# A change to a kernel

A Trainium2 kernel in raw Bass. Each change is traced through the code before it is run; then its result is given, and at the end why.

## The inputs

The reference program's inputs, by name, type and shape:

~~~text
x: float32 [8, 128, 256]
ctx_2048: float32 [8, 128, 256]
mask_BxS2_bk0: bool [8, 128]
L0_xattn_W_qkv: float32 [768, 256]
L0_xattn_W_o: float32 [256, 256]
L0_xattn_beta_q: float32 []
L0_xattn_beta_k: float32 []
L0_xattn_gate: float32 []
L0_xattn_log_tau: float32 []
L0_ffn_gate_w: float32 [256, 8]
L0_ffn_w1: float32 [8, 256, 128]
L0_ffn_b1: float32 [8, 128]
L0_ffn_w2: float32 [8, 128, 256]
L0_ffn_b2: float32 [8, 256]
L0_ffn_shared_w1: float32 [256, 256]
L0_ffn_shared_b1: float32 [256]
L0_ffn_shared_w2: float32 [256, 256]
L0_ffn_shared_b2: float32 [256]
L1_xattn_Wq: float32 [256, 256]
L1_xattn_Wk: float32 [256, 256]
L1_xattn_Wv: float32 [256, 256]
L1_ffn_gate_w: float32 [8, 256]
L1_ffn_w1: float32 [8, 256, 176]
L1_ffn_w3: float32 [8, 256, 176]
L1_ffn_w2: float32 [8, 176, 256]
L1_ffn_sw1: float32 [256, 352]
L1_ffn_sw3: float32 [256, 352]
L1_ffn_sw2: float32 [352, 256]
L2_ffn_router_w: float32 [64, 256]
L2_ffn_gate_up_proj: float32 [64, 128, 256]
L2_ffn_down_proj: float32 [64, 256, 64]
L2_ffn_shared_gate_w: float32 [64, 256]
L2_ffn_shared_up_w: float32 [64, 256]
L2_ffn_shared_down_w: float32 [256, 64]
L2_ffn_shared_expert_gate_w: float32 [1, 256]
L3_xattn_Wh: float32 [2, 128, 128]
L3_xattn_wg_w: float32 [256, 256]
L3_xattn_wo_w: float32 [256, 256]
L3_xattn_gn_gamma: float32 [256]
L3_xattn_gn_beta: float32 [256]
L3_ffn_w_gate: float32 [256, 8]
L3_ffn_w_gate_up: float32 [8, 256, 256]
L3_ffn_w_down: float32 [8, 128, 256]
L3_ffn_w_sh_gate_up: float32 [256, 1024]
L3_ffn_w_sh_down: float32 [512, 256]
~~~

## The kernel

This version passes the check below. Parts that the changes do not touch are left out, as marked.

~~~python
from contextlib import ExitStack
import concourse.bass as bass
from concourse import mybir
F32 = mybir.dt.float32
F32R = mybir.dt.float32r
F16 = mybir.dt.float16
BF16 = mybir.dt.bfloat16
I32 = mybir.dt.int32
U8 = mybir.dt.uint8
ALU = mybir.AluOpType
ACT = mybir.ActivationFunctionType
AX = mybir.AxisListType
# ... lines 13 to 15 left out
B = 8
T = B * P
PAIRS = B // 2
# ... lines 19 to 56 left out
SCHEDULE1 = {
    "raw": {2: 8, 3: 10}, "raw_copy": {2: 12, 3: 14}, "squares": {2: 10, 3: 12},
    "scale": {1: 13}, "rows": {4: 14, 5: 14, 6: 14, 7: 15},
    "high": {2: 0, 3: 5, 4: 18, 5: 19, 6: 21, 7: 24},
    "low": {1: 0, 2: 1, 3: 4, 4: 16, 5: 17, 6: 19, 7: 22},
    "turn": {1: 0, 2: 3, 3: 5, 4: 16, 5: 18, 6: 20, 7: 23},
# ... lines 63 to 79 left out
def program(nc, x_in, ctx_t, ctx_n, mask_in, small_in, coef_in, b2_in, gamma_in, beta_in,
            decay_in, ident_in, w_in, gates, out, blocks=8):
    with ExitStack() as ctx:
# ... lines 83 to 235 left out
        def norms_before(block):
            return PAIRS * (block + (1 if block > 6 else 0))
# ... lines 238 to 297 left out
        def _(pool):
# ... lines 299 to 305 left out
            def norm(block):
                for p in range(PAIRS):
                    power(block, p)
# ... lines 309 to 330 left out
            norm(0)
# ... lines 332 to 349 left out
            if blocks > 2:
                norm(2)
# ... lines 352 to 376 left out
            if blocks > 4:
                norm(4)
            if blocks > 5:
                norm(5)
                every_chunk(pool, 2, gate)
            if blocks > 6:
                norm(6)
# ... lines 384 to 392 left out
            if blocks > 7:
                norm(7)
                every_chunk(pool, 3, gate)
        @block_.tensor
        def _(pe):
# ... lines 398 to 418 left out
            def turn(q, bank):
                pe.wait_ge(xn_ready, q + 1)
                for k in range(K):
                    for t in range(2):
                        at_ = k * D + t * P
                        last = pe.transpose(ps[:, bank, at_:at_ + P], xn[:, (2 * q + t) % 4, k * P:(k + 1) * P], ident[:, :])
                last.then_inc(xt_ps, 1)
            def norm(block):
                for p in range(PAIRS):
                    turn(norms_before(block) + p, 4 + p)
# ... lines 429 to 444 left out
            def queries(r):
                pe.wait_ge(xl_ready, norms_before(2) + (r + 1 if r < 2 else PAIRS))
                if r == 3:
                    pe.wait_ge(qk_sq, B + r)
                for t in range(2):
                    last = product(ps[:, 4 + min(r, 2), t * D:(t + 1) * D], x_tile(2 * r + t), weight(4))
                last.then_inc(qk_ps, 1)
            def stacks(z, bank):
                pe.wait_ge(st_lo, z + 1)
                for g in range(GROUPS1):
                    part = stk[:, z % 2, 4 * g:4 * g + 4, :, :].rearrange("p j r d -> p (j r d)")
                    last = pe.transpose(ps16[:, bank, g * P:(g + 1) * P], part, ident16[:, :])
                last.then_inc(qt_ps, 1)
            def keys_values(b):
                if b % 4 >= 2:
                    pe.wait_ge(qk_sq, b - 1)
                    pe.wait_ge(r1_ready, b - 1)
                elif b >= 4:
                    pe.wait_ge(qt_ready, b - 1)
                product(ps[:, 2 + b % 2, 0:D], ctx_tile(b), weight(2)).then_inc(qk_ps, 1)
                product(ps[:, 2 + b % 2, D:2 * D], ctx_tile(b), weight(3)).then_inc(v_ps, 1)
            def key_stacks(z):
                if z % 4 < 2:
                    pe.wait_ge(qk_sq, z + 3)
                    pe.wait_ge(r1_ready, z + 3)
                else:
                    pe.wait_ge(qt_ready, z - 1)
                stacks(z, key_bank(z))
            def last_keys():
                for h in range(2):
                    for s in range(2):
                        parts = ((g_h, ch), (g_h, cl), (g_l, ch))
                        for m, (a, b_) in enumerate(parts):
                            last = pe.matmul(ps[:, 2 * h + s, :], a[:, h, :], b_[:, h, s * HALF:(s + 1) * HALF],
                                             start=m == 0, stop=m == 2)
                        last.then_inc(pre_ps, 1)
            def last_values(b):
                if b < 4:
                    pe.wait_ge(pre_lo, 6 + b)
                else:
                    pe.wait_ge(pre_hi, 14 + b - 4)
                for h in range(2):
                    t = slice(b * P, (b + 1) * P)
                    wh = slice(WH_AT + (h - 1) * P, WH_AT + (h + 1) * P)
                    for m, (a, w) in enumerate(((ch, sw_h), (ch, sw_l), (cl, sw_h))):
                        last = pe.matmul(ps[:, b % 4, h * D:(h + 1) * D], a[:, h, t], w[:, wh],
                                         start=m == 0, stop=m == 2)
                last.then_inc(pre_ps, 1)
            def attend0():
                norm(0)
                keys0()
                pe.wait_ge(pre_lo, 4)
                def scores(p):
                    for b in (2 * p, 2 * p + 1):
                        pe.wait_ge(xl_ready, p + 1)
                        if b >= 2:
                            pe.wait_ge(sc_read, b - 1)
                        product(ps[:, b % 2, 0:D], x_tile(b),
                                lambda k: (mk_h[:, k, p * D:(p + 1) * D], mk_l[:, k, p * D:(p + 1) * D])).then_inc(sc_ps, 1)
                scores(0)
                pe.wait_ge(xl_ready, PAIRS)
                values0()
                pe.wait_ge(small_lo, 2)
                keys_values(0)
                keys_values(1)
                pe.wait_ge(const_ready, 3)
                for p in range(PAIRS):
                    if p + 1 < PAIRS:
                        scores(p + 1)
                    if p:
                        keys_values(2 * p)
                        keys_values(2 * p + 1)
                    pe.wait_ge(pre_hi, 8)
                    if p == PAIRS - 1 and blocks > 1:
                        pe.wait_ge(xl_ready, norms_before(1) + 1)
                    for b in (2 * p, 2 * p + 1):
                        pe.wait_ge(ep_ready, b + 1)
                        pe.transpose(ps[:, 4 + (p + 1) % PAIRS, (b % 2) * P:(b % 2 + 1) * P], ep[:, b % 2, :],
                                     ident[:, :]).then_inc(ept_ps, 1)
                    if p == 0:
                        pe.wait_ge(pre_lo, 5)
                    for b in (2 * p, 2 * p + 1):
                        pe.wait_ge(ept_ready, b + 1)
                        pe.matmul(ps[:, 4 + p, (b % 2) * D:(b % 2 + 1) * D], ept[:, b % 2, :], vw0[:, b, :],
# ... lines 529 to 536 stand in the diff
            def attend2():
                nb = norms_before(4)
                norm(4)
                def scores(p):
                    pe.wait_ge(xl_ready, nb + p + 1)
                    pe.wait_ge(sc_read, B + p)
                    for t in range(2):
                        last = product(ps[:, t, 0:D], x_tile(2 * p + t),
                                       lambda k: (ch[:, k, p * D:(p + 1) * D], cl[:, k, p * D:(p + 1) * D]))
                    last.then_inc(sc_ps, 1)
                scores(0)
                for p in range(PAIRS):
                    if p + 1 < PAIRS:
                        scores(p + 1)
                    if p == 0:
                        pe.wait_ge(ld_n, 16)
                    pe.wait_ge(ex_ready, B + 2 * p + 2)
                    if p >= 2:
                        pe.wait_ge(ept_ready, B + 2 * p - 2)
                    for t in range(2):
                        last = pe.transpose(ps[:, 2 + p % 2, t * P:(t + 1) * P], ex[:, t, :], ident[:, :])
                    last.then_inc(ept_ps, 2)
                    pe.wait_ge(ept_ready, B + 2 * p + 2)
                    for t in range(2):
                        last = pe.matmul(ps[:, 4 + p, t * D:(t + 1) * D], ept[:, t, :], cn[:, 2 * p + t, :],
                                         start=True, stop=True)
# ... lines 563 to 570 stand in the diff
                if g:
                    pe.wait_ge(s_ready, after(i, 2 * (g - 1) + h + 1, 4))
                    pe.wait_ge(t_ready, after(i, 2 * (g - 1) + h + 1, 4))
                for m in range(2 if f.up else 1):
                    def w(k):
                        a = m * D + k * P
                        return wup_h[:, g % 2, a:a + P], wup_l[:, g % 2, a:a + P]
                    last = product(ps[:, 2 * h + m, :], w, x_half(h))
                last.then_inc(up_ps, 1)
            def down(n, c, i):
                f, g = FFN[n], FFN[n].base + c
                pe.wait_ge(wdn_lo, after(i, g + 1, 2))
                if c == 0:
                    pe.wait_ge(gt_ready, 2 * n + 2)
                for b in range(B):
                    if b % 4 == 0:
                        pe.wait_ge(tl_ready, after(i, 2 * g + b // 4 + 1, 4))
                    dst = ps[:, 4 + b // 2, (b % 2) * D:(b % 2 + 1) * D]
                    t = slice(b * P, (b + 1) * P)
                    parts = ((th, wdn_h), (th, wdn_l), (tl, wdn_h))
                    for m, (a, w) in enumerate(parts):
                        last = pe.matmul(dst, a[:, g % 2, t], w[:, g % 2, :],
                                         start=c == 0 and i is None and b % 2 == 0 and m == 0,
                                         stop=c == f.chunks - 1 and m == 2, skip_group_check=True)
                    if c == f.chunks - 1 and b in (1, 3, 5):
                        last.then_inc(y_ps, 1)
# ... lines 597 to 604 stand in the diff
                        pe.wait_ge(o1_read, 2 * B)
                    gate_w = lambda k: (sw_h[:, gate_cols(n, k)], sw_l[:, gate_cols(n, k)])
                    product(ps[0:f.gate_rows, 4 + 2 * h, :], gate_w, x_half(h)).then_inc(lt_ps, 1)
                def logit_rows(h):
                    pe.wait_ge(lt_ready, 2 * n + h + 1)
                    for t in range(4):
                        last = pe.transpose(ps[:, 5 + 2 * h, t * LP:t * LP + f.gate_rows],
                                            lgt[0:f.gate_rows, h, t * P:(t + 1) * P],
                                            ident[0:f.gate_rows, 0:f.gate_rows])
                    last.then_inc(lg_ps, 1)
                def gate_cols_(h):
                    pe.wait_ge(gw_ready, 2 * n + h + 1)
                    for t in range(4):
                        last = pe.transpose(ps[0:f.gate_rows, 4 + 2 * h, t * P:(t + 1) * P],
# ... lines 619 to 624 stand in the diff
                up(n, 0, None, 1)
                logit_rows(1)
                if n == 0:
                    for z in (4, 5, 6):
                        key_stacks(z)
                gate_cols_(0)
                if n == 0:
                    key_stacks(7)
                gate_cols_(1)
                def chunk(n, c, i):
                    if c:
                        up(n, c, i, 0)
                        up(n, c, i, 1)
                        down(n, c - 1, i)
                every_chunk(pe, n, chunk)
                if n == 0:
                    for b in range(B):
                        pe.matmul(ps[:, 4 + b // 2, (b % 2) * D:(b % 2 + 1) * D], gt[0:f.experts + 1, b * P:(b + 1) * P],
                                  b2[:, :], start=False, stop=False, skip_group_check=True)
                down(n, f.chunks - 1, None)
            def scores1(u):
                b, s, j = u // 8, (u // 4) % 2, u % 4
                if j == 0:
                    pe.wait_ge(qt_ready, B + b + 1)
                if u >= 4:
                    pe.wait_ge(e1_ready, u - 3)
                r = slice(32 * j, 32 * j + 32)
                for g in range(4):
                    last = pe.matmul(ps[:, j, g * P:(g + 1) * P], kst[r, b, 4 * s + g, :], qst[r, b % 4, 4 * s + g, :],
                                     start=True, stop=True)
                last.then_inc(s1_ps, 1)
            def mix1(u):
                b, s, j = u // 8, (u // 4) % 2, u % 4
                pe.wait_ge(el_ready, u + 1)
                if j == 0 and b:
                    pe.wait_ge(o1_read, 2 * b + s - 1)
                for g in range(4):
                    head = 4 * (4 * s + g) + j
                    at_ = (head - 16 * s) * VW
                    for m, e in enumerate((eh, el)):
                        last = pe.matmul(ps[:, 4 + s, at_:at_ + VW], e[:, j, g * P:(g + 1) * P], vp[:, b, head, :],
                                         start=j == 0 and g == 0 and m == 0, stop=True, skip_group_check=True)
                last.then_inc(o1_ps, 1)
            def attend1():
                nb = norms_before(2)
                last_keys()
                turn(nb, 4)
                turn(nb + 1, 5)
                last_values(0)
                last_values(1)
                queries(0)
                turn(nb + 2, 6)
                last_values(2)
                last_values(3)
                queries(1)
                turn(nb + 3, 7)
                for b in range(4, B):
                    last_values(b)
                def turn_stack(b):
                    if b:
                        pe.wait_ge(qt_ready, B + b)
                    stacks(B + b, 7)
                pe.wait_ge(xl_ready, nb + PAIRS)
                turn_stack(0)
                pe.wait_ge(pre_hi, 21)
                for u in range(4):
                    scores1(u)
                mine = {"raw": queries, "turn": turn_stack}
                if blocks > 3:
                    mine["xturn"] = lambda p: turn(norms_before(3) + p, 6)
                for u in range(8 * B):
                    if u + 4 < 8 * B:
                        scores1(u + 4)
                    mix1(u)
# ... lines 699 to 706 stand in the diff
                            last = pe.matmul(ps[:, h, 0:2 * P], w[:, h, b * P:(b + 1) * P],
                                             xs[:, h, b, :, :].rearrange("p r t -> p (r t)"),
                                             start=b == 0 and m == 0, stop=b == B - 1 and m == 1, skip_group_check=True)
                    if b == B - 1:
                        last.then_inc(a_ps, 1)
                    if b >= 2:
                        pe.wait_ge(wr_ready, b - 1)
                    product(ps[:, 2 + b % 2, 0:D], x_tile(b), weight(5)).then_inc(wg_ps, 1)
                for s in range(2):
                    for h in range(2):
                        pe.wait_ge(a_ready, h + 1)
                        pe.matmul(ps[:, 4 + 2 * s + h, :], at[:, h, :],
                                  vw[:, h, 4 * s:4 * s + 4, :].rearrange("p b e -> p (b e)"),
                                  start=True, stop=True).then_inc(o_ps, 1)
                for i in range(PAIRS + 3):
                    if i < PAIRS:
                        q = nb + PAIRS + i
                        if i >= 2:
                            pe.wait_ge(xl_ready, q - 1)
                        turn(q, i % 2)
                    if 1 <= i <= PAIRS:
                        p = i - 1
                        pe.wait_ge(xl_ready, nb + PAIRS + p + 1)
                        pe.wait_ge(ya_ready, 4 * (p // 2) + 4)
# ... lines 731 to 737 stand in the diff
            if blocks > 1:
                experts(0)
            if blocks > 2:
                attend1()
            if blocks > 3:
                experts(1)
            if blocks > 4:
                attend2()
            if blocks > 5:
                experts(2)
            if blocks > 6:
                retain()
            if blocks > 7:
                experts(3)
        @block_.scalar
        def _(act):
            def high(q, p, bank):
                act.wait_ge(xt_ps, q + 1)
                act.activation(xs[:, :, 2 * p:2 * p + 2, 0, :],
                               ps[:, bank, :].rearrange("p (k t c) -> p k t c", k=K, t=2), ACT.Copy).then_inc(xh_ready, 1)
            def norm(block):
                for p in range(PAIRS):
                    high(norms_before(block) + p, p, 4 + p)
            def split_up(n, c, i):
                f, g = FFN[n], FFN[n].base + c
                act.wait_ge(w_loaded[g % 2], after(i, 16 * (g // 2 + 1), 16))
                if g >= 2:
                    act.wait_ge(up_ps, after(i, 2 * (g - 1), 4))
                act.activation(wup_h[:, g % 2, 0:f.width - D], wraw[:, g % 2, 0:f.width - D], ACT.Copy).then_inc(wup_hi, 1)
            def split_down(n, c, i):
                f, g = FFN[n], FFN[n].base + c
                act.wait_ge(w_loaded[g % 2], after(i, 16 * (g // 2 + 1), 16))
                if g >= 2:
                    act.wait_ge(dn_ps, after(i, g - 1, 2))
                act.activation(wdn_h[:, g % 2, :], wraw[:, g % 2, f.width - D:f.width], ACT.Copy).then_inc(wdn_hi, 1)
            def gate_rows_load(n, c, i):
                f = FFN[n]
                if c < f.plain or c >= f.chunks:
                    return
                slot, j = gated(n, c) % 2, gated(n, c)
                if j >= 2:
                    g0 = f.base + c - 2 if c - 2 >= f.plain else FFN[n - 1].base + FFN[n - 1].chunks - (2 - (c - f.plain))
                    act.wait_ge(t_ready, after(i, 2 * g0 + 2, 4))
                for r, size, e in segments(n, c):
                    if i is None:
                        src = gates[n][e:e + 1, :]
                    else:
                        src = gates[n][bass.ds((4 if n == 2 else 2) * i + e, 1), :]
                    act.dma_start(gb[r:r + size, slot, :], src.broadcast_to([size, T])).then_inc(g_loaded[slot], 16)
            def activate(n, c, i):
                f, g = FFN[n], FFN[n].base + c
                for h in range(2):
                    act.wait_ge(up_ps, after(i, 2 * g + h + 1, 4))
                    if g:
                        act.wait_ge(t_ready, after(i, 2 * (g - 1) + h + 1, 4))
                    bias = 0.0
                    if f.bias:
                        bias = wraw[:, g % 2, f.width:f.width + 1]
                    act.activation(s_act[:, h, :], ps[:, 2 * h, :], f.act, bias=bias).then_inc(s_ready, 1)
            def chunk(n, c, i):
                f, g = FFN[n], FFN[n].base + c
                nxt = (n, c + 1) if c + 1 < f.chunks else (n + 1, 0)
                if c:
                    if g + 1 < CHUNKS:
                        split_up(*nxt, i)
                    activate(n, c, i)
                    if c + 1 == f.plain:
                        act.wait_ge(g_stored, 16 * (n + 1))
                    gate_rows_load(n, c + 1, i)
                if g + 1 < CHUNKS:
                    split_down(*nxt, i)
                for h in range(2):
                    act.wait_ge(t_ready, after(i, 2 * g + h + 1, 4))
# ... lines 811 to 819 stand in the diff
                    stack_high(4)
                    stack_high(5)
                split_up(n, 1, None)
                for h in range(2):
                    act.wait_ge(ld_ready, 2 * n + h + 1)
                    if f.gate_rows > f.experts:
                        act.activation(le[:, h, :, f.experts:f.gate_rows], lg[:, h, :, f.experts:f.gate_rows], ACT.Exp, scale=-1.0)
                    act.activation(le[:, h, :, 0:f.experts], le[:, h, :, 0:f.experts], ACT.Exp).then_inc(le_ready, 1)
                    if n == 0:
                        key_out(4 + h)
                        stack_high(6 + h)
                if n == 0:
                    key_out(6)
                activate(n, 0, None)
                for h in range(2):
                    act.wait_ge(gt_ps, 2 * n + h + 1)
                    act.activation(gt[0:f.gate_rows, h * HALF:(h + 1) * HALF], ps[0:f.gate_rows, 4 + 2 * h, :],
                                   ACT.Copy).then_inc(gt_ready, 1)
                if n == 0:
                    key_out(7)
                act.wait_ge(gt_ready, 2 * n + 2)
                act.dma_start(gates[n], gt[0:f.gate_rows, :]).then_inc(g_stored, 16)
                if f.plain == 0:
                    act.wait_ge(g_stored, 16 * (n + 1))
                    for c in (0, 1):
                        gate_rows_load(n, c, None)
                every_chunk(act, n, chunk)
            def key_out(z):
                stack_out(z, ps16[:, key_bank(z), :], kst[:, z, :, :])
            def exponentials0(p):
                for b in (2 * p, 2 * p + 1):
                    act.wait_ge(negm_ready, b + 1)
                    act.activation(ex[:, b % 2, :], sc[:, b % 2, :], ACT.Exp, bias=negm[:, b % 2:b % 2 + 1]).then_inc(ex_ready, 1)
            def attend0():
                heads = lambda a: a.rearrange("p (n d) -> p n d", d=HD1)
                for p in range(PAIRS):
                    for b in (2 * p, 2 * p + 1):
                        act.wait_ge(v_ps, b + 1)
                        raw(b, ps[:, 2 + b % 2, 0:D])
                        act.activation(vp[:, b, :, 0:HD1], heads(ps[:, 2 + b % 2, D:2 * D]), ACT.Copy).then_inc(v1_ready, 1)
                    act.wait_ge(ept_ps, 2 * p + 2)
                    if p:
                        act.wait_ge(av_ps, 2 * p)
                    act.activation(ept[:, :, :], ps[:, 4 + (p + 1) % PAIRS, 0:2 * P].rearrange("p (t c) -> p t c", t=2),
                                   ACT.Copy).then_inc(ept_ready, 2)
                    for b in (2 * p, 2 * p + 1):
                        act.wait_ge(r1_ready, b + 1)
                        act.activation(vp[:, b, :, HD1:2 * HD1], heads(vres[:, b % 2, 0, :]), ACT.Copy).then_inc(v2_ready, 1)
                    if p and blocks > 1:
# ... lines 869 to 876 stand in the diff
                            stack_high(z)
                            key_out(z - 1)
                        key_out(3)
            def attend2():
                norm(4)
                for p in range(PAIRS):
                    act.wait_ge(negm_ready, B + p + 1)
                    act.wait_ge(ept_ps, B + 2 * p)
                    for t in range(2):
                        b = 2 * p + t
                        act.activation(ex[:, t, :], sc[:, t, :], ACT.Exp, bias=negm[:, t:t + 1],
                                       accum_out=esum[:, b:b + 1]).then_inc(ex_ready, 1)
                    act.wait_ge(ept_ps, B + 2 * p + 2)
                    act.wait_ge(av_ps, B + 2 * p)
                    act.activation(ept[:, :, :], ps[:, 2 + p % 2, 0:2 * P].rearrange("p (t c) -> p t c", t=2),
# ... lines 892 to 899 stand in the diff
                    act.wait_ge(st_lo, z - 3)
                act.activation(qf[:, z % 4, :], src, ACT.Copy)
                if z >= 2:
                    act.wait_ge(ss_read, z - 1)
                act.activation(sq[:, z % 2, :], src, ACT.Square).then_inc(qk_sq, 1)
            def stack_high(z):
                act.wait_ge(qn_ready, z + 1)
                if z >= 2:
                    act.wait_ge(qt_ps, z - 1)
                for r in ((0, 2) if z < B else (0, 1)):
                    last = act.activation(stk[:, z % 2, :, r, :], qf[:, z % 4, :].rearrange("p (n d) -> p n d", d=HD1), ACT.Copy)
                last.then_inc(st_hi, 1)
            def stack_out(z, src, dst):
                act.wait_ge(qt_ps, z + 1)
                if z >= B + 4:
                    act.wait_ge(s1_ps, 8 * (z - B - 4) + 8)
                act.activation(dst.rearrange("p g t -> p (g t)"), src, ACT.Copy).then_inc(qt_ready, 1)
            def attend1():
                nb = norms_before(2)
                for m in range(4):
                    act.wait_ge(pre_ps, 10 + m)
                    act.activation(mk_h[:, m // 2, (m % 2) * HALF:(m % 2 + 1) * HALF], ps[:, m, :], ACT.Copy).then_inc(pre_hi, 1)
                def last_values(b):
                    act.wait_ge(pre_ps, 14 + b)
                    act.activation(vw[:, :, b, :], ps[:, b % 4, :].rearrange("p (h e) -> p h e", h=2)[:, :, P:2 * P],
                                   ACT.Copy).then_inc(pre_hi, 1)
                def queries(r):
                    act.wait_ge(qk_ps, B + r + 1)
                    act.wait_ge(st_lo, B if r < 2 else B + 2 * r - 2)
                    src = ps[:, 4 + min(r, 2), :].rearrange("p (t d) -> p t d", t=2)
                    act.activation(qf[:, 2 * (r % 2):2 * (r % 2) + 2, :], src, ACT.Copy)
                    act.wait_ge(ss_read, B + r)
                    act.activation(sq[:, :, :], src, ACT.Square).then_inc(qk_sq, 1)
                high(nb, 0, 4)
                high(nb + 1, 1, 5)
                last_values(0)
                last_values(1)
                queries(0)
                high(nb + 2, 2, 6)
                last_values(2)
                last_values(3)
                queries(1)
                high(nb + 3, 3, 7)
                for b in range(4, B):
                    last_values(b)
                out = lambda b: stack_out(B + b, ps16[:, 7, :], qst[:, b % 4, :, :])
                stack_high(B)
                stack_high(B + 1)
                out(0)
                mine = {"raw_copy": queries, "high": lambda b: stack_high(B + b), "out": out}
                if blocks > 3:
                    mine["xhigh"] = lambda p: high(norms_before(3) + p, p, 6)
                for u in range(8 * B):
                    act.wait_ge(s1_ps, u + 1)
                    if u >= 4:
                        act.wait_ge(el_ready, u - 3)
                    act.activation(e1[:, u % 4, :], ps[:, u % 4, :], ACT.Exp, scale=HD1 ** -0.5).then_inc(e1_ready, 1)
                    between(u, mine)
            def retain():
                nb = norms_before(6)
                norm(6)
                for b in range(B):
                    act.wait_ge(wg_ps, b + 1)
                    act.activation(wr[:, b, :], ps[:, 2 + b % 2, 0:D], ACT.Relu).then_inc(wr_ready, 1)
                for b in range(B):
                    act.wait_ge(nm3_ready, b // 4 + 1)
                    src = ps[:, 4 + 2 * (b // 4):6 + 2 * (b // 4), (b % 4) * P:(b % 4 + 1) * P]
                    act.activation(ya[:, b, :].rearrange("p (h e) -> p h e", h=2), src, ACT.Identity,
                                   bias=nm3[:, b:b + 1], scale=rs3[:, b:b + 1]).then_inc(ya_ready, 1)
# ... lines 969 to 975 stand in the diff
                act.wait_ge(wait, 16)
                act.activation(dst, src, ACT.Copy).then_inc(split_hi, 1)
            norm(0)
            for n in range(3):
                split_high(n)
            act.wait_ge(ld_m, LD_M)
            act.activation(cwork[:, 0:1], cvec[:, 2:3], ACT.Exp, scale=-1.0)
            act.activation(cwork[:, 1:2], cvec[:, 3:4], ACT.Exp).then_inc(coef_exp, 1)
            split_high(3)
            for m in range(4):
                act.wait_ge(pre_ps, m + 1)
                act.activation(mk_h[:, m // 2, (m % 2) * HALF:(m % 2 + 1) * HALF], ps[:, m, :], ACT.Copy).then_inc(pre_hi, 1)
            exponentials0(0)
            split_high(4)
            for p in range(PAIRS):
                act.wait_ge(pre_ps, 5 + p)
                act.activation(vw0[:, 2 * p:2 * p + 2, :], ps[:, 4 + p, :].rearrange("p (t d) -> p t d", t=2), ACT.Copy).then_inc(pre_hi, 1)
            act.wait_ge(pre_ps, 9)
            act.activation(g_h[:, :, :], ps[:, 4, 0:2 * P].rearrange("p (h d) -> p h d", h=2), ACT.Copy).then_inc(pre_hi, 1)
            if blocks > 1:
                split_up(0, 0, None)
                split_down(0, 0, None)
            attend0()
            if blocks > 1:
                experts(0)
            if blocks > 2:
                attend1()
            if blocks > 3:
                act.wait_ge(o1_ps, 8 * B)
                act.dma_start(cn[:, :, :], ctx_n.rearrange("b p d -> p b d")).then_inc(ld_n, 16)
                experts(1)
            if blocks > 4:
                attend2()
            if blocks > 5:
                experts(2)
            if blocks > 6:
                retain()
            if blocks > 7:
                experts(3)
        @block_.vector
        def _(dve):
            steps = [0]
            def step(instruction):
                instruction.then_inc(dve_step, 1)
                steps[0] += 1
                return steps[0]
            def stats(block, p):
                r = PAIRS * block + p
                if block:
                    dve.wait_ge(x_added, r - PAIRS + 1)
                for t in range(2):
                    n = step(dve.bn_stats(stat[:, r % 2, t, :], x[:, 2 * p + t, :]))
                dve.wait_ge(dve_step, n)
                for t in range(2):
                    n = step(dve.bn_aggr(mv[:, r % 2, t, :], stat[:, r % 2, t, :]))
                dve.wait_ge(dve_step, n)
                dve.tensor_scalar(var_eps[:, r % 2, :], mv[:, r % 2, :, 1], LN_EPS, None, ALU.add).then_inc(mv_ready, 1)
            def normal(block, p):
                r, q = PAIRS * block + p, norms_before(block) + p
                dve.wait_ge(rstd_ready, r + 1)
                if q >= 2:
                    dve.wait_ge(xt_ps, q - 1)
                for t in range(2):
                    last = dve.tensor_scalar(xn[:, (2 * q + t) % 4, :], x[:, 2 * p + t, :], mv[:, r % 2, t, 0:1],
                                             rstd[:, r % 2, t:t + 1], ALU.subtract, ALU.mult)
                last.then_inc(xn_ready, 1)
            def low(q, p, bank):
                dve.wait_ge(xh_ready, q + 1)
                dve.tensor_tensor(xs[:, :, 2 * p:2 * p + 2, 1, :],
                                  ps[:, bank, :].rearrange("p (k t c) -> p k t c", k=K, t=2),
                                  xs[:, :, 2 * p:2 * p + 2, 0, :].bitcast(F32), ALU.subtract).then_inc(xl_ready, 1)
            def add_bank(block, p):
                if block in (1, 3, 5, 7) and p == PAIRS - 1:
                    f = FFN[block // 2]
                    dve.wait_ge(dn_ps, f.base + f.chunks)
                else:
                    dve.wait_ge(y_ps, {1: 0, 3: 3, 5: 6, 6: 9, 7: 13}[block] + p + 1)
                xp = x[:, 2 * p:2 * p + 2, :].rearrange("p t d -> p (t d)")
                dve.tensor_tensor(xp, ps[:, 4 + p, :], xp, ALU.add).then_inc(x_added, 1)
            def add_scaled(block, p):
# ... lines 1056 to 1062 left out
            def boundary(block, add, also=None):
                nb = norms_before(block + 1)
# ... lines 1065 to 1068 left out
                for i in range(PAIRS + 2):
# ... lines 1070 to 1074 left out
                    if i >= 2:
                        low(nb + i - 2, i - 2, 4 + i - 2)
# ... lines 1077 to 1128 left out
            def attend0():
                nb = norms_before(1)
                heads = lambda a: a.rearrange("p (n d) -> p n d", d=HD1)
                for p in range(PAIRS):
# ... lines 1133 to 1157 left out
                    if p >= 2 and blocks > 1:
                        low(nb + p - 2, p - 2, 4 + p - 2)
                add_scaled(0, PAIRS - 1)
                if blocks > 1:
                    stats(1, PAIRS - 1)
                    low(nb + PAIRS - 2, PAIRS - 2, 4 + PAIRS - 2)
                    normal(1, PAIRS - 1)
                    low(nb + PAIRS - 1, PAIRS - 1, 4 + PAIRS - 1)
# ... lines 1166 to 1197 left out
            def chunk(n, c, i):
# ... lines 1199 to 1205 left out
                for h in range(2):
# ... lines 1207 to 1215 left out
                    elif not f.up:
# ... lines 1217 to 1312 left out
            def prepare1(i):
                if i < 4:
                    last_keys(i)
                elif i == 4:
                    squares2(0)
            def attend1():
                nb = norms_before(3)
# ... lines 1320 to 1326 left out
                if blocks > 3:
                    mine.update(stats=lambda p: stats(3, p), normal=lambda p: normal(3, p), xlow=lambda p: low(nb + p, p, 6))
# ... lines 1329 to 1335 left out
                if blocks > 3:
                    stats(3, PAIRS - 1)
                    normal(3, PAIRS - 1)
                    low(nb + PAIRS - 1, PAIRS - 1, 7)
            def retain():
                nb = norms_before(6)
# ... lines 1342 to 1368 left out
                def finish(p):
                    q = nb + PAIRS + p
# ... lines 1371 to 1378 left out
                for i in range(PAIRS + 4):
                    if i < PAIRS:
                        finish(i)
                    if 1 <= i <= PAIRS:
                        low(nb + PAIRS + i - 1, i - 1, (i - 1) % 2)
# ... lines 1384 to 1389 left out
                    if i >= 4 and blocks > 7:
                        low(norms_before(7) + i - 4, i - 4, 4 + i - 4)
# ... lines 1392 to 1425 left out
            if blocks > 4:
# ... lines 1427 to 1431 left out
                nb = norms_before(5)
                front2(0)
                front2(1)
                for p in range(PAIRS):
# ... lines 1436 to 1441 left out
                    if blocks > 5:
                        normal(5, p)
                        if p:
                            low(nb + p - 1, p - 1, 4 + p - 1)
                if blocks > 5:
                    low(nb + PAIRS - 1, PAIRS - 1, 4 + PAIRS - 1)
# ... lines 1448 to 1526 left out
~~~

## The check

Each version is built for the chip and then run in the instruction-level simulator with its race detector on. The run must end, and the outputs must be finite and agree with the reference within bounds. A version can fail by a data race, a semaphore race, a deadlock, NaN or inf, wrong values, a read of memory that it has not written, or a refusal by the build. The simulator fills memory that was never written with NaN and refuses most reads of bytes that still belong to an earlier tile.

## Change 1, to the kernel above

~~~diff
--- before.py
+++ after.py
@@ -529,8 +529,6 @@
                                   start=True, stop=True).then_inc(av_ps, 1)
                     if p and blocks > 1:
                         turn(norms_before(1) + p - 1, 4 + p - 1)
-                    if p == PAIRS - 1 and blocks > 1:
-                        turn(norms_before(1) + p, 4 + p)
                     if p == 1:
                         for z in range(4):
                             key_stacks(z)
@@ -563,8 +561,6 @@
                     last.then_inc(av_ps, 2)
                     if p and blocks > 5:
                         turn(norms_before(5) + p - 1, 4 + p - 1)
-                if blocks > 5:
-                    turn(norms_before(5) + PAIRS - 1, 4 + PAIRS - 1)
             def up(n, c, i, h):
                 f, g = FFN[n], FFN[n].base + c
                 pe.wait_ge(wup_lo, after(i, g + 1, 2))
@@ -597,8 +593,6 @@
                 last.then_inc(dn_ps, 1)
             def experts(n):
                 f, nb = FFN[n], norms_before(2 * n + 1)
-                if n == 1:
-                    turn(nb + PAIRS - 1, 7)
                 def logits(h):
                     pe.wait_ge(xl_ready, nb + 2 * h + 2)
                     if n == 1:
@@ -619,6 +613,7 @@
                                             lm[:, h, t, 0:f.gate_rows], ident[:, :])
                     last.then_inc(gt_ps, 1)
                 logits(0)
+                turn(nb + PAIRS - 1, 7)
                 up(n, 0, None, 0)
                 logits(1)
                 logit_rows(0)
@@ -699,8 +694,10 @@
                     between(u, mine)
             def retain():
                 nb = norms_before(6)
-                norm(6)
+                turn(nb, 4)
                 for b in range(B):
+                    if b % 2 == 0 and b < B - 2:
+                        turn(nb + b // 2 + 1, 5 + b // 2)
                     pe.wait_ge(xl_ready, nb + b // 2 + 1)
                     for h in range(2):
                         for m, w in enumerate((mk_h, mk_l)):
@@ -731,7 +728,7 @@
                         for t in range(2):
                             last = product(ps[:, 4 + p, t * D:(t + 1) * D], x_tile(2 * p + t), weight(6))
                         last.then_inc(y_ps, 1)
-                    if i >= 3 and blocks > 7:
+                    if 3 <= i < PAIRS + 2 and blocks > 7:
                         turn(norms_before(7) + i - 3, 4 + i - 3)
             pe.wait_ge(ld_i, 16)
             attend0()
@@ -811,9 +808,9 @@
                     act.activation(th[:, g % 2, h * HALF:(h + 1) * HALF], tt[:, h, :], ACT.Copy).then_inc(th_ready, 1)
             def experts(n):
                 f = FFN[n]
-                if n == 1:
-                    high(norms_before(3) + PAIRS - 1, PAIRS - 1, 7)
                 for h in range(2):
+                    if h:
+                        high(norms_before(2 * n + 1) + PAIRS - 1, PAIRS - 1, 7)
                     act.wait_ge(lt_ps, 2 * n + h + 1)
                     act.activation(lgt[0:f.gate_rows, h, :], ps[0:f.gate_rows, 4 + 2 * h, :], ACT.Copy).then_inc(lt_ready, 1)
                 if n == 0:
@@ -869,8 +866,6 @@
                         high(norms_before(1) + p - 1, p - 1, 4 + p - 1)
                     if p + 1 < PAIRS:
                         exponentials0(p + 1)
-                    elif blocks > 1:
-                        high(norms_before(1) + p, p, 4 + p)
                     if p == 1:
                         stack_high(0)
                         for z in range(1, 4):
@@ -892,8 +887,6 @@
                                    ACT.Copy).then_inc(ept_ready, 2)
                     if p and blocks > 5:
                         high(norms_before(5) + p - 1, p - 1, 4 + p - 1)
-                if blocks > 5:
-                    high(norms_before(5) + PAIRS - 1, PAIRS - 1, 4 + PAIRS - 1)
             def raw(z, src):
                 act.wait_ge(qk_ps, z + 1)
                 if z >= 4:
@@ -969,7 +962,7 @@
                 for i in range(PAIRS + 3):
                     if i < PAIRS:
                         high(nb + PAIRS + i, i, i % 2)
-                    if i >= 3 and blocks > 7:
+                    if 3 <= i < PAIRS + 2 and blocks > 7:
                         high(norms_before(7) + i - 3, i - 3, 4 + i - 3)
             def split_high(n):
                 wait, dst, src = SPLITS(ld_c, ld_s, craw, sraw, ch, sw_h)[n]
~~~

### Trace

1. The hunks, in order.
 - Hunk 1, PE `attend0`: drops the p = 3 `turn` (bank 7, `xt_ps`, reads `xn`).
 - Hunk 2, PE `attend2`: drops the last `turn` (bank 7).
 - Hunk 3, PE `experts`: drops the n == 1 `turn(nb + PAIRS - 1, 7)` at the head.
 - Hunk 4, PE `experts`: adds `turn(nb + PAIRS - 1, 7)` for every n, after `logits(0)`.
 - Hunk 5, PE `retain`: replaces `norm(6)` by `turn(nb, 4)` plus turns into banks 5, 6 and 7 inside the b loop.
 - Hunk 6, PE `retain`: the block-7 turns stop at i = 5.
 - Hunk 7, scalar `experts`: the n == 1 `high` goes; a `high` for every n is placed before the h = 1 copy (`xs`, `xh_ready`).
 - Hunks 8 and 9, scalar `attend0` and `attend2`: drop the last `high`.
 - Hunk 10, scalar `retain`: block-7 highs stop at i = 5.

2. Counts of `xt_ps` and `xh_ready`. For n = 0, `nb = norms_before(1)` = 4 and the moved pair is q = 7; for n = 1, q = 15; for n = 2, q = 23. For n = 3, `norms_before(7)` = 4·8 = 32 and q = 35; the retain loop now gives i = 3, 4, 5, so q = 32, 33, 34. Each norm still has four turns and four highs, in rising q on both engines. The counts hold.

3. Can the moved turn in `experts(0)` close a cycle? PE: `logits(0)` waits `xl_ready` nb + 2 = 6, then the turn waits `xn_ready` 8. Vector `attend0` runs `low(nb + p - 2, ...)` at p = 2 and 3, giving `xl_ready` 5 and 6, needing highs 4 and 5, which scalar issues at p = 1 and 2 of its loop. `logits(0)` can therefore run. Vector then does `low` for q = 6, using the high scalar still issues at p = 3, and `normal(1, PAIRS - 1)`, which feeds the turn. Scalar takes `lt_ps` 1, copies, then waits `xt_ps` 8 from the turn. Vector's last `low` gives `xl_ready` 8, which `logits(1)` awaits. The chain runs forward and no cycle appears here.

4. Does bank 7 hold something unread when the n = 0 turn writes it? It held the attention output of pair 3, read by `add_scaled(0, PAIRS - 1)`. That read precedes stats and `normal(1, PAIRS - 1)`, since `stats` waits `x_added`, and `normal` raises `xn_ready`, which the turn waits on. The later writer of bank 7 is `logit_rows(1)`, in `ps[:, 5 + 2 * h, ...]`; it comes after `logits(1)`, which waits for `xl_ready` nb + 4, the read of bank 7 by `low`. `logits(0)` uses bank 4, whose pair-0 `low` is inside `xl_ready` nb + 2. Closed.

5. The same for n = 1. Bank 7 was last used by `stacks(B + b, 7)` with b up to 7. `scores1` for b = 7 waits `qt_ready` 16, raised by `stack_out` after its read. Bank 4, used by `mix1`, is covered by `pe.wait_ge(o1_read, 2 * B)` in `logits`. For n = 2, pairs 0 to 2 are turned inside the `attend2` loop at p = 1, 2, 3, and vector reaches `normal(5, 3)` with `low(nb + 2)` next, so `xn_ready` 24 is raised before any wait on q = 23. Vector's final `low` waits for the new scalar high, which needs only `logits(0)` (`xl_ready` 22) and the turn. No cycle.

6. The retain tail and n = 3. Vector runs `low(norms_before(7) + i - 4, ...)` for i = 4 to 7. Pairs 0 to 2 at i = 4 to 6 have their highs at scalar i = 3 to 5. Pair 3 at i = 7 waits for the high in `experts(3)`. `logits(0)` needs `xl_ready` 34, raised at i = 5. This part also runs forward.

7. The head of `retain` on PE, nb = 24. `turn(24, 4)` raises `xt_ps` to 25. At b = 0, `if b % 2 == 0 and b < B - 2` holds and `turn(25, 5)` is issued; b = 1 issues none; b = 2 issues `turn(26, 6)`; b = 4 issues `turn(27, 7)`; b = 6 fails `b < 6`. All four turns exist, into banks 5 to 7, and the accumulation in banks 0 and 1 (`ps[:, h, 0:2 * P]`) is not touched by them, so the open groups keep their flags: the Trainium skill puts the clearing at the bank written (PSUM).

8. Is the PE free to get from b = 0 to b = 4? Within the loop stands `if b >= 2: pe.wait_ge(wr_ready, b - 1)`. At b = 0 the `xl_ready` 25 wait needs `high(24)` and its `low`, both available; `product` into bank 2 raises `wg_ps` to 1. At b = 1 the product goes to bank 3 and `wg_ps` becomes 2. At b = 2, `turn(26, 6)` raises `xt_ps` to 27, `xl_ready` 26 is met, the matmuls run, then PE waits for `wr_ready` 1.

9. Who raises `wr_ready`? Scalar `retain`: `act.activation(wr[:, b, :], ps[:, 2 + b % 2, 0:D], ACT.Relu).then_inc(wr_ready, 1)`. In front of that loop scalar still has `norm(6)`, which no hunk alters. It expands to `high(24, 0, 4)`, `high(25, 1, 5)`, `high(26, 2, 6)`, `high(27, 3, 7)`, each behind `act.wait_ge(xt_ps, q + 1)`. The fourth waits for `xt_ps` 28. Only `turn` raises that, and q = 27 is turned at PE b = 4.

10. Could either side pass anyway? PE at b = 2 waits for `wr_ready` 1; the Relu for b = 0 sits behind scalar's wait for `xt_ps` 28; `xt_ps` is 27 until PE reaches b = 4. Each engine takes its own stream in order, and a wait holds what follows it. The old `norm(6)` on PE issued all four turns before the loop, so scalar could finish its highs. The vector lines of `retain` are left out, but none could supply `xt_ps`, a count of PE transposes. `wr_ready` as used matches one Relu per b, freeing banks 2 and 3 in turn. The cycle is independent of timing.

11. Weighing. The `experts` moves and the trimmed tail hold up under their counts. The split turns of `retain` close a cycle between PE (`wr_ready` 1 at b = 2) and scalar (`xt_ps` 28 in `norm(6)`), met on every schedule with the default `blocks=8`. Both engines then wait for ever, ahead of any output comparison. The forecast is a deadlock.

Verdict before the run: it deadlocks (chance of passing: 3 in 100).

### Result

The version deadlocked.

~~~text
DeadlockException: Deadlock detected!
simulate(): machine quiescent with 76 timeline(s) still parked — deadlock:
  core 0 I-192: parked on SemWait { wait: SyncWait { sync_type: semaphore, id: 139, ant_name: Some("t_ready"), wait_mode: sem_ge_imm, wait_value: Some(116), wait_reg: None }, receive_overhead_ns: 0 }
  core 0 I-4021: parked on SemWait { wait: SyncWait { sync_type: semaphore, id: 179, ant_name: Some("wr_ready"), wait_mode: sem_ge_imm, wait_value: Some(1), wait_reg: None }, receive_overhead_ns: 29 }
~~~

## Trying a fix

Steps 9 and 10 found this fault: I-4021's `wr_ready` 1 is PE's wait at b = 2. I-192's `t_ready` 116 likely waits downstream; only two of 76 waiters are shown. Scalar's highs must follow PE's new turn order, which keeps the split turns.

~~~diff
--- before.py
+++ after.py
@@ -951,6 +951,8 @@
             def retain():
                 nb = norms_before(6)
-                norm(6)
+                high(nb, 0, 4)
                 for b in range(B):
+                    if b % 2 == 0 and b < B - 2:
+                        high(nb + b // 2 + 1, b // 2 + 1, 5 + b // 2)
                     act.wait_ge(wg_ps, b + 1)
                     act.activation(wr[:, b, :], ps[:, 2 + b % 2, 0:D], ACT.Relu).then_inc(wr_ready, 1)
~~~

Scalar now needs `xt_ps` 26 before Relu 0, 27 before Relu 2 and 28 before Relu 4. PE raises each before it waits for `wr_ready` 1 at b = 2 or 3 at b = 4. Four highs remain, in rising q, from banks 4 to 7, and PE's `xl_ready` waits are unchanged. The risk is a left-out vector line that relied on all four turns coming first, or a fault in the `experts` moves hidden until now. A pass is likely. Chance of passing: 88 in 100.

The patched version passed the check.

The run confirms that the build and the simulator accept the kernel with scalar's highs in PE's turn order; no chip ran it. The patch cures the cycle and keeps the change's split turns and its `experts` moves. It gives up scalar's batch of four highs ahead of the Relu loop. The `experts` moves passed only together with it, so no run tested them alone. Calling `t_ready` 116 downstream was a guess.

## Why change 1 failed

An engine takes its own stream in order, so a wait for a count must not stand ahead of an increment that the raiser of that count needs first. Before the change, PE's `norm(6)` issued all four turns ahead of its loop, so scalar's batch of highs could finish first.

By the code a chip would stall too (not run): the Trainium skill's page on hangs lists an unsatisfiable set of semaphore waits as a cause.

The trace in hindsight. The forecast was right. Step 9 decided it by setting scalar's unaltered `norm(6)` beside the split turns, and step 10 closed the cycle. One slip, without effect, is in step 7: the four turns go into banks 4 to 7, not 5 to 7.

Step 8's "`xl_ready` 26 is met" rested partly on left-out vector lines; the parked wait for `wr_ready`, which stands after it in PE's printed code, bears it out. The message names no engine: the wait is taken as PE's because PE's is the only printed wait for `wr_ready`, and it asks for 1 at b = 2. Step 4 took bank 7's reader from `add_scaled`, whose body is left out. The patched version passes with the moved turns and highs of steps 3 to 6 still in place, which settles that doubt for the simulator. Scalar's wait for `xt_ps` 28 is not among the two waiters shown. That the patch, which moves only scalar's highs, ends the deadlock bears out step 10's inference that no left-out line raised `xt_ps` to 28.

To carry over. When instructions issued as one batch are interleaved into a loop that waits on another engine, check that engine's matching consumers: a batch of waits left ahead of its own loop can need an increment that the first engine makes only after an increment from that loop.
